# A change to a kernel

A Trainium2 kernel in raw Bass. Each change is traced through the code before it is run; then its result is given, and at the end why.

## The inputs

From the reference program:

~~~python
kernel_name = 'mk_hybrid_d1_jaxref_r4_9d0803'
~~~

The reference program's inputs, by name, type and shape:

~~~text
L0_attn_a_x: float32 [2, 2048, 256]
L0_attn_a_Wq: float32 [256, 256]
L0_attn_a_bq: float32 [256]
L0_attn_a_Wk: float32 [256, 64]
L0_attn_a_bk: float32 [64]
L0_attn_a_Wv: float32 [256, 64]
L0_attn_a_bv: float32 [64]
L0_attn_a_Wo: float32 [256, 256]
L0_attn_a_bo: float32 [256]
L0_attn_b_Wq: float32 [256, 256]
L0_attn_b_Wk: float32 [256, 256]
L0_attn_b_Wv: float32 [256, 256]
L0_attn_b_Wo: float32 [256, 256]
L0_attn_b_Wg1: float32 [256, 16]
L0_attn_b_Wg2: float32 [16, 256]
L0_attn_b_ln_w: float32 [256]
L0_attn_b_ln_b: float32 [256]
L0_ffn_cn_w1: float32 [256, 256]
L0_ffn_cn_b1: float32 [256]
L0_ffn_cn_w2: float32 [256, 128]
L0_ffn_cn_b2: float32 [128]
L0_ffn_cn_w3: float32 [128, 64]
L0_ffn_cn_b3: float32 [64]
L0_ffn_cn_w4: float32 [64, 1]
L0_ffn_cn_b4: float32 [1]
L0_ffn_gc_w1: float32 [256, 128]
L0_ffn_gc_b1: float32 [128]
L0_ffn_gc_w2: float32 [128, 64]
L0_ffn_gc_b2: float32 [64]
L0_ffn_gc_w3: float32 [64, 1]
L0_ffn_gc_b3: float32 [1]
L0_ffn_adaptive_range: float32 [1]
~~~

## The kernel

This version passes the check below. Parts that the changes do not touch are left out, as marked.

~~~python
from contextlib import ExitStack
import numpy as np
import concourse.bass as bass
from concourse import mybir
F32 = mybir.dt.float32
BF16 = mybir.dt.bfloat16
ACT = mybir.ActivationFunctionType
ALU = mybir.AluOpType
AX_X = mybir.AxisListType.X
P = 128
BATCH, SEQ, DIM = 2, 2048, 256
TOKENS = BATCH * SEQ
KT = DIM // P
CH = 512
NCH = TOKENS // CH
HEADS, KV_HEADS, HD = 16, 4, 16
GROUP = HEADS // KV_HEADS
KVD = KV_HEADS * HD
EPS = 1e-5
CPG = SEQ // CH
NKV = BATCH * KV_HEADS
STEPS = NKV * CPG
# ... lines 23 to 28 stand in the diff
ROWS_M = ROWS + 2
STORED = 3 * (KT + 1)
LOADED = 16 * (len(Q_STACK) + len(K_STACK))
BEHIND = 2
GANG = 4
CYCLES = 3
FN = CYCLES * NCH
# ... lines 36 to 39 left out
Y_LAG = 5
LAG = 3
TILES = TOKENS // P
TPB = SEQ // P
HPK = P // HD
def hybrid_block(nc, x, wq, bq, wk, bk, wv, bv, wo, bo, lq, lk, lv, lo, g1, g2, ln_w, ln_b,
                 c1, d1, c2, d2, c3, d3, c4, d4, e1, f1, e2, f2, e3, f3, ar,
                 ident_in, cos_in, sin_in, causal_in, head_in, diag_in, sign_in, out):
    with ExitStack() as ctx:
# ... lines 49 to 52 left out
        q_scr = nc.dram_tensor("q_scr", [STEPS, GROUP, 3, HD, CH], BF16, kind="Internal").ap()
        k_scr = nc.dram_tensor("k_scr", [NKV, 3, HD, SEQ], BF16, kind="Internal").ap()
        o_scr = nc.dram_tensor("o_scr", [STEPS, GROUP, 32, CH], F32, kind="Internal").ap()
        inv_scr = nc.dram_tensor("inv_scr", [STEPS * GROUP, CH], F32, kind="Internal").ap()
        ps = ctx.enter_context(nc.psum_tensor("ps", [P, 8, CH], F32))
        XT = sb("XT", [P, KT, TOKENS])
# ... lines 59 to 62 left out
        pick = sb("pick", [P, GANG, P])
# ... lines 64 to 66 left out
        wo_s = sb("wo_s", [P, KT, DIM])
# ... lines 68 to 82 left out
        sin_s = sb("sin_s", [P, TPB, HD // 2])
        causal = sb("causal", [P, P])
        head = sb("head", [P, HPK])
        diag = sb("diag", [P, HEADS, HD])
        bias = sb("bias", [P, 20])
        BQ, BK, BO, D1, D2, D3, D4, F1, F2, F3, AR, LW, LB, SG = 0, 2, 3, 5, 7, 8, 9, 10, 11, 12, 13, 14, 16, 18
# ... lines 89 to 94 left out
        weights = [
            (wq_s[:], tiled(wq)),
            (wkk_s[:, :, 0:KVD], tiled(wk)), (wkk_s[:, :, KVD:2 * KVD], tiled(wk)), (wv_s[:], tiled(wv)),
            (bias[0:KVD, BK:BK + 1], col(bk)), (bias[KVD:P, BK:BK + 1], col(bk)),
            (bias[:, D2:D2 + 1], col(d2)), (bias[0:64, D3:D3 + 1], col(d3)),
            (bias[:, D4:D4 + 1], col(d4).broadcast_to((P, 1))),
            (bias[:, F1:F1 + 1], col(f1)), (bias[0:64, F2:F2 + 1], col(f2)),
            (bias[:, F3:F3 + 1], col(f3).broadcast_to((P, 1))),
            (bias[:, AR:AR + 1], col(ar).broadcast_to((P, 1))),
            (bias[:, SG:SG + 1], sign_in),
            (bv_s[:], bv.rearrange("(a n) -> a n", a=1).broadcast_to((P, KVD))),
            (wo_s[:], tiled(wo)), (c1_s[:], tiled(c1)), (c2_s[:], tiled(c2)), (c3_s[:], c3),
# ... lines 107 to 115 left out
        for at_, v in ((BQ, bq), (BO, bo), (D1, d1), (LW, ln_w), (LB, ln_b)):
            for kt in range(KT):
                weights.append((bias[:, at_ + kt:at_ + kt + 1], col(v[kt * P:(kt + 1) * P])))
        x_row = sb("x_row", [P, 2, 4, DIM])
        sq = sb("sq", [P, 2, KT, CH])
# ... lines 121 to 126 stand in the diff
        negm = sb("negm", [HD, 2, P], BF16)
        gmc = sb("gmc", [P, KT, NCH])
        gm = sb("gm", [P, KT, BATCH])
        gh1 = sb("gh1", [P, BATCH])
# ... lines 131 to 133 left out
        WORK = 13 * 1024
        work = sb("work", [P, WORK])
        at = [0]
        def take(*shape, dt=F32):
            n = int(np.prod(shape))
            words = n if dt == F32 else n // 2
            ap = work[:, at[0]:at[0] + words]
            at[0] += words
            assert at[0] <= WORK, at[0]
            if dt != F32:
                ap = ap.bitcast(dt)
            names = "abcd"[:len(shape)]
            return ap.rearrange(f"p ({' '.join(names)}) -> p {' '.join(names)}", **dict(zip(names, shape)))
        qkf = take(2, 3, CH)
        part = take(2, 3, 3, CH, dt=BF16)
        projections_end = at[0]
        at[0] = 0
        kb, qb = take(2, SEQ, dt=BF16), take(2, GROUP, CH, dt=BF16)
        vst = take(2, KTILES, 32)
# ... lines 153 to 160 stand in the diff
        at[0] = 0
        y_st8 = take(2, KT, P)
        qk_a, qk_r = take(2, 2 * DIM), take(2, 2 * DIM)
        rt = take(4, 2 * HEADS, HD // 2)
        v_r, gate = take(2, DIM), take(2, DIM)
        k_t, q_t = take(2, KT, P), take(2, KT, P)
        q_x = take(KT, HPK, P)
        e_m = take(HEADS, P)
        s_x = take(HEADS, 32)
        o_t = take(CH)
        o_r, o_n = take(2, DIM), take(2, DIM)
# ... lines 172 to 178 stand in the diff
        var_e = sb("var_e", [P, 2])
        rstd = sb("rstd", [P, 2])
        mhalf = sb("mhalf", [P, 1])
        names = """id_ld w_ld consts cols c_dve x_tr x_eva x_evd ln_mean ln_cent ln_sq ln_var ln_std ln_rec ln_out g_var g_std g_rec g_bc
            p_mm p_act p_res p_mid p_low p_val v_ones kb_ones a_mm a_max a_fin a_tr
            nm_hi nm_lo m_ld qk_mm exp_ok pv_mm o_ev v_st den_ld den_inv inv_st o_norm o_mm
            o_res f_csum f_sum f_g f_ga f_cb f_h1 f_a1 f_h2 f_a2 f_h3 f_a3 f_z f_th f_cs f_tw f_up f_out
# ... lines 186 to 188 left out
        S = {n: sem(n) for n in names}
        (id_ld, w_ld, consts, cols, c_dve, x_tr, x_eva, x_evd, ln_mean, ln_cent, ln_sq, ln_var, ln_std, ln_rec, ln_out, g_var, g_std, g_rec, g_bc,
         p_mm, p_act, p_res, p_mid, p_low, p_val, v_ones, kb_ones, a_mm, a_max, a_fin, a_tr,
         nm_hi, nm_lo, m_ld, qk_mm, exp_ok, pv_mm, o_ev, v_st, den_ld, den_inv, inv_st, o_norm, o_mm,
         o_res, f_csum, f_sum, f_g, f_ga, f_cb, f_h1, f_a1, f_h2, f_a2, f_h3, f_a3, f_z, f_th, f_cs, f_tw, f_up, f_out,
# ... lines 194 to 196 left out
        x_ld, p_st, qa_ld, qb_ld, o_st, o_ld, y_st = (
            [sem(f"{n}{p}") for p in range(2)] for n in ("x_ld", "p_st", "qa_ld", "qb_ld", "o_st", "o_ld", "y_st"))
        def ch(c):
            return slice(c * CH, (c + 1) * CH)
        def kv_of(s):
            return s // (CPG * KV_HEADS) * KV_HEADS + s % KV_HEADS
        def is_tile(m):
            return not isinstance(m, int) or 0 <= m < TILES
# ... lines 205 to 217 left out
        def wait(eng, s, value):
            if not isinstance(value, int) or value > 0:
                eng.wait_ge(s, value)
        block = ctx.enter_context(nc.Block())
        @block.sync
        def _(sp):
            xr = x.rearrange("b (c t p) f -> (b c) p t f", t=4, p=P)
            yr = out.rearrange("b (c t p) f -> (b c) p t f", t=4, p=P)
            sp.dma_start(ident[:], ident_in).then_inc(id_ld, 16)
            share = -(-len(weights) // (NCH - 1))
            for c in range(NCH):
                wait(sp, x_tr, c - 1)
                sp.dma_start(x_row[:, c % 2], xr[c]).then_inc(x_ld[c % 2], 16)
                if c >= 1:
                    for dst, src in weights[(c - 1) * share:c * share]:
                        sp.dma_start(dst, src).then_inc(w_ld, 16)
            def load(q_dst, k_dst, p, s, done):
                done = done[p]
                row = 0
                for first, n in Q_STACK:
                    sp.dma_start(q_dst[row:row + n * HD, p],
                                 q_scr[s, :, 0:n].rearrange("j r d n -> (r d) j n")).then_inc(done, 16)
                    row += n * HD
                row = 0
                for first, n in K_STACK:
                    sp.dma_start(k_dst[row:row + n * HD, p],
                                 k_scr[kv_of(s), first:first + 1].broadcast_to((n, HD, SEQ))).then_inc(done, 16)
                    row += n * HD
            for c in range(NCH):
                b, c4 = c // CPG, c % CPG
                for pt, done in ((0, p_act), (1, p_mid), (2, p_low)):
                    sp.wait_ge(done, c + 1)
                    for kt in range(KT):
                        s = c * KV_HEADS + 2 * kt
                        sp.dma_start(q_scr[s:s + 2, :, pt].rearrange("g j d n -> (g j) d n"),
                                     part[:, c % 2, pt, kt, :]).then_inc(p_st[c % 2], 16)
                    sp.dma_start(k_scr[b * KV_HEADS:(b + 1) * KV_HEADS, pt, :, ch(c4)],
                                 part[0:64, c % 2, pt, 2, :]).then_inc(p_st[c % 2], 16)
                if c == CPG - 1:
                    for p in range(2):
                        sp.wait_ge(p_st[p], 16 * STORED * (c + 1) // 2)
                    for s in (0, 1):
# ... lines 260 to 271 stand in the diff
                load(qb, kb, p, s + 2, qb_ld)
            def refill_max(s, p):
                sp.wait_ge(a_tr, s + 1)
                load(qa, ka, p, s + 2, qa_ld)
            for s in (0, 1):
                load(qb, kb, s, s, qb_ld)
            sp.wait_ge(nm_lo, 1)
            for r in range(2):
                sp.dma_start(qb[ROWS + r:ROWS + r + 1, 0].rearrange("p j n -> p (j n)"), negm[:, r, :]).then_inc(m_ld, 16)
            refill_max(0, 0)
            with sp.Fori(0, STEPS // 2 - 2) as i:
                for p in range(2):
                    leave(2 * i + p, p, True)
                    refill(2 * i + p, p)
                    refill_max(2 * i + p + 1, 1 - p)
            leave(STEPS - 4, 0, True)
            refill(STEPS - 4, 0)
# ... lines 289 to 299 stand in the diff
                    sp.dma_start(a_in[:, c % 2, kt, :],
                                 o_scr[s:s + 2, :, 0:HD, :].rearrange("g j d n -> (g j) d n")).then_inc(o_ld[c % 2], 16)
            def load_inverses(c):
                for kt in range(KT):
                    r = (c * KV_HEADS + 2 * kt) * GROUP
# ... lines 305 to 321 stand in the diff
                sp.dma_start(yr[c], x_row[:, c % 2]).then_inc(y_st[c % 2], 16)
            for p in range(2):
                sp.wait_ge(y_st[p], 16 * NCH // 2)
        @block.tensor
        def _(pe):
            mm = pe.matmul
            def mean(k, c):
                wait(pe, ln_cent, k * NCH + c - 1)
                for kt in range(KT):
                    m = mm(ps[:, 5 + c % 2, :], ones[:], XT[:, kt, ch(c)], start=kt == 0, stop=kt == KT - 1)
                m.then_inc(ln_mean, 1)
            def variance(k, v):
                pe.wait_ge(ln_sq, k * NCH + v + 1)
                wait(pe, ln_std, k * NCH + v)
                for kt in range(KT):
                    m = mm(ps[:, 7, :], ones[:], sq[:, v % 2, kt, :], start=kt == 0, stop=kt == KT - 1)
                m.then_inc(ln_var, 1)
            def gang_variance(k, g):
                pe.wait_ge(ln_sq, k * NCH + GANG * (g + 1))
                wait(pe, g_std, 2 * (k - 1) + g)
                for kt in range(KT):
                    for j in range(GANG):
                        m = mm(ps[32 * j:32 * j + 32, 7, :], ones[:, 0:32], sq_gang[:, j, kt, :],
                               start=kt == 0, stop=kt == KT - 1)
                m.then_inc(g_var, 1)
            def spread_root(k, c):
                g, j = c // GANG, c % GANG
                pe.wait_ge(g_rec, 2 * (k - 1) + g + 1)
                if c >= 2:
                    pe.wait_ge(ln_out, k * NCH + c - 1)
                mm(ps[:, 3 + c % 2, :], pick[:, j, :], rec[:, g, :], start=True, stop=True).then_inc(g_bc, 1)
# ... lines 353 to 358 stand in the diff
                    for c in chunks:
                        spread_root(k, c)
                        if then and c >= 2:
                            then(c - 2)
                means(0, 1, 2, 3, 4)
                gang_variance(k, 0)
                means(5, 6, 7)
                roots(0, 1, 2, 3)
                gang_variance(k, 1)
                if early:
                    early()
                roots(4, 5, 6, 7)
                if then:
                    then(6)
                    then(7)
# ... lines 374 to 384 left out
            def project_chunk(c):
# ... lines 386 to 388 left out
                for n in range(3):
                    for kt in range(KT):
                        w = wq_s[:, kt, n * P:(n + 1) * P] if n < KT else wkk_s[:, kt, :]
                        mm(ps[:, n, :], w, YT[:, kt, ch(c)], start=kt == 0, stop=kt == KT - 1)
                for t in range(4):
                    for kt in range(KT):
                        tok = c * CH + t * P
                        m = mm(ps[:, 3, t * KVD:(t + 1) * KVD], YT[:, kt, tok:tok + P], wv_s[:, kt, :],
# ... lines 397 to 401 left out
            for c in range(NCH + BEHIND):
                if c < NCH:
                    mean(0, c)
# ... lines 405 to 410 left out
            def max_mm(i, p, n):
# ... lines 412 to 415 left out
                if n == 2:
                    wait(pe, nm_lo, s)
                if half == 0:
                    wait(pe, a_max, MAXU * s + u - 1)
                m = mm(ps[:, 2 * (u % 2) + half, :], qa[0:ROWS, p, j, qt * P:(qt + 1) * P],
                       ka[0:ROWS, p, (2 * hk + half) * CH:(2 * hk + half + 1) * CH], start=True, stop=True)
                if half == 1:
                    m.then_inc(a_mm, 1)
# ... lines 424 to 429 stand in the diff
                    pe.wait_ge(exp_ok, UNITS * s + GROUP * (t + 1))
                    if t == 0:
                        pe.wait_ge(v_st, s + 1)
                        wait(pe, o_ev, s)
                    for j in range(GROUP):
                        m = mm(ps[32 * j:32 * j + 32, 7, :], vst[:, p, t, :], prob[:, (GROUP * t + j) % 8, :],
                               start=t == 0, stop=t == KTILES - 1)
                    m.then_inc(pv_mm, 1)
                def maxima(k):
                    n = k + AHEAD
                    if n < MAXMM and ahead >= 1:
                        max_mm(i + p, 1 - p, n)
                    if n >= MAXMM and ahead >= 2:
                        max_mm(i + 1, p, n - MAXMM)
                pe.wait_ge(qb_ld[p], LOADED * (i + 1))
                pe.wait_ge(m_ld, 32 * (s + 1))
                for t in range(KTILES):
                    for j in range(GROUP):
                        u = GROUP * t + j
                        wait(pe, exp_ok, UNITS * s + u - 2)
                        mm(ps[:, 4 + u % 3, :], kb[0:ROWS_M, p, t * P:(t + 1) * P], qb[0:ROWS_M, p, j, :],
                           start=True, stop=True).then_inc(qk_mm, 1)
# ... lines 452 to 457 stand in the diff
            for n in range(MAXMM):
                max_mm(0, 0, n)
            max_transpose(0)
            for n in range(AHEAD):
                max_mm(0, 1, n)
            pe.wait_ge(kb_ones, 1)
            step(0, 0, 2)
            step(0, 1, 2)
            with pe.Fori(1, STEPS // 2 - 1) as i:
                step(i, 0, 2)
# ... lines 468 to 482 stand in the diff
            def feed_forward(k, ready):
                base = k * FN
                def global_net(layer):
                    if layer == 0:
                        pe.wait_ge(f_sum, k + 1)
                        for kt in range(KT):
                            m = mm(ps[:, 5, 0:BATCH], e1_s[:, kt, :], gm[:, kt, :], start=kt == 0, stop=kt == KT - 1)
                    else:
                        pe.wait_ge(f_ga, 3 * k + layer)
                    if layer == 1:
                        m = mm(ps[0:64, 6, 0:BATCH], e2_s[:], gh1[:], start=True, stop=True)
                    if layer == 2:
                        m = mm(ps[:, 5, 0:BATCH], e3_s[:], gh2[0:64, :], start=True, stop=True)
                    m.then_inc(f_g, 1)
                def layers(n, c, has):
                    if has(0):
# ... lines 499 to 504 left out
                        for mt in range(KT):
                            for kt in range(KT):
                                m = mm(ps[:, mt, :], c1_s[:, kt, mt * P:(mt + 1) * P], YT[:, kt, ch(c)],
                                       start=kt == 0, stop=kt == KT - 1)
                        m.then_inc(f_h1, 1)
                    if has(-1):
# ... lines 511 to 513 left out
                        for kt in range(KT):
                            m = mm(ps[:, 2, :], c2_s[:, kt, :], h1[:, (c - 1) % 2, kt, :], start=kt == 0, stop=kt == KT - 1)
                        m.then_inc(f_h2, 1)
                    if has(-2):
# ... lines 518 to 522 left out
                        mm(ps[0:64, 3, :], c3_s[:], h2[:, (c - 2) % 2, :], start=True, stop=True).then_inc(f_h3, 1)
                    if has(-3):
# ... lines 525 to 527 left out
                        mm(ps[:, 4, :], c4_s[0:64, :], h3[0:64, (c - 3) % 2, :], start=True, stop=True).then_inc(f_z, 1)
                def first(n):
                    layers(n, n, lambda d: n + d >= 0)
                layer_norm(2 * k + 1, ready, early=lambda: first(0))
# ... lines 532 to 537 left out
                with pe.Fori(1, CYCLES - 1) as cy:
                    for c in range(NCH):
                        layers(cy * NCH + c, c, lambda d: True)
                for n in range(FN - NCH, FN + LAG):
# ... lines 542 to 547 stand in the diff
                    if half == 0:
                        wait(pe, y_evd, c - 1)
                    else:
                        wait(pe, y_eva, c)
                    for t in (2 * half, 2 * half + 1):
                        for kt in range(KT):
                            tok = c * CH + t * P
# ... lines 555 to 561 stand in the diff
                pe.wait_ge(ln_out, 2 * NCH + c + 1)
                wait(pe, l_hg, c - 1)
                for kt in range(KT):
                    m = mm(ps[0:HD, c % 2, :], g1_s[:, kt, :], YT[:, kt, ch(c)], start=kt == 0, stop=kt == KT - 1)
                m.then_inc(l_hm, 1)
            layer_norm(2, lambda c: pe.wait_ge(f_out, c + 1), gate_inner)
# ... lines 568 to 570 left out
            def project_qk(n, p):
                pe.wait_ge(l_ys, n + 1)
                wait(pe, l_silu, n)
                for kt in range(KT):
                    m = mm(ps[:, 0, :], y_st8[:, p, kt, :], lqk_s[:, kt, :], start=kt == 0, stop=kt == KT - 1)
                m.then_inc(l_qk, 1)
            def project_vg(n, p):
                wait(pe, l_v, n)
                wait(pe, l_gate, n)
                for kt in range(KT):
                    mm(ps[:, 1, 0:DIM], y_st8[:, p, kt, :], lv_s[:, kt, :], start=kt == 0, stop=kt == KT - 1)
                mm(ps[:, 1, DIM:2 * DIM], hg_tile[:, p, :], g2_s[:], start=True, stop=True).then_inc(l_vg, 1)
# ... lines 583 to 591 left out
            def energy(n, p, quarter):
# ... lines 593 to 597 left out
                mm(ps[:, 3 + half, :], k_t[:, p, kt, :], q_x[:, kt, 4 * half:4 * half + 4, :],
                   start=True, stop=True).then_inc(l_e, 1)
            def attend(n, p, first):
# ... lines 601 to 608 left out
                for g in range(4):
                    for j in range(4):
                        h = 4 * g + j
                        m = mm(ps[32 * j:32 * j + HD, 6, g * P:(g + 1) * P], v_r[:, p, h * HD:(h + 1) * HD], e_m[:, h, :],
                               start=False, stop=g == 3, skip_group_check=True)
                m.then_inc(l_o, 1)
                for kt in range(KT):
                    m = mm(ps[:, 5, kt * P:(kt + 1) * P], qk_r[:, p, DIM + kt * P:DIM + (kt + 1) * P],
# ... lines 617 to 633 left out
            def out_proj(n, p):
# ... lines 635 to 637 left out
                for mt in range(KT):
                    for kt in range(KT):
                        m = mm(ps[:, 7, mt * P:(mt + 1) * P], lo_s[:, kt, mt * P:(mt + 1) * P], on_t[:, p, kt, :],
                               start=kt == 0, stop=kt == KT - 1)
                m.then_inc(l_w, 1)
            def pipeline(n, p, place):
                if is_tile(n):
                    energy(n, p, 0)
# ... lines 646 to 656 stand in the diff
                if is_tile(n):
                    attend(n, p, isinstance(n, int) and n % TPB == 0)
                if is_tile(n - 2):
                    out_proj(n - 2, p)
                if is_tile(n - 1):
                    norm_turn(n - 1, 1 - p)
            project_qk(0, 0)
            project_qk(1, 1)
# ... lines 665 to 670 left out
            feed_forward(1, lambda c: pe.wait_ge(l_x, 4 * (c + 1)))
            for c in range(NCH + LAG - Y_LAG, NCH):
                rows_again(c)
        @block.scalar
        def _(act):
            fn = act.activation
            for c in range(NCH):
                act.wait_ge(x_tr, c + 1)
                act.copy(XT[:, 0, ch(c)], ps[:, 2 * (c % 2), :]).then_inc(x_eva, 1)
            def squares(k, c, dst):
                act.wait_ge(ln_cent, k * NCH + c + 1)
                fn(dst, YT[:, :, ch(c)], ACT.Square).then_inc(ln_sq, 1)
            def root(v):
                act.wait_ge(ln_var, v + 1)
                wait(act, ln_rec, v - 1)
                fn(std[:, v % 2, :], ps[:, 7, :], ACT.Sqrt, bias=eps[:]).then_inc(ln_std, 1)
            def layer_norm(k):
                for g in range(NCH // GANG):
                    for j in range(GANG):
                        squares(k, GANG * g + j, sq_gang[:, j])
                    act.wait_ge(g_var, 2 * (k - 1) + g + 1)
                    fn(std[:, g, :], ps[:, 7, :], ACT.Sqrt, bias=eps[:]).then_inc(g_std, 1)
# ... lines 693 to 717 left out
            def step(i, p):
                s = 2 * i + p
                for t in range(KTILES):
                    for j in range(GROUP):
# ... lines 722 to 725 left out
                        fn(prob[:, u % 8, :], ps[:, 4 + u % 3, :], ACT.Exp, scale=HD ** -0.5).then_inc(exp_ok, 1)
                act.wait_ge(pv_mm, KTILES * (s + 1))
                wait(act, o_st[p], 16 * i)
# ... lines 729 to 735 left out
            def feed_forward(k):
                base = k * FN
                def global_net(layer):
                    act.wait_ge(f_g, 3 * k + layer + 1)
                    if layer == 0:
                        fn(gh1[:], ps[:, 5, 0:BATCH], ACT.Gelu, bias=bias[:, F1:F1 + 1], scale=1.0 / SEQ).then_inc(f_ga, 1)
                    if layer == 1:
                        fn(gh2[0:64, :], ps[0:64, 6, 0:BATCH], ACT.Gelu, bias=bias[0:64, F2:F2 + 1]).then_inc(f_ga, 1)
                    if layer == 2:
                        fn(gth[:], ps[:, 5, 0:BATCH], ACT.Tanh, bias=half_b[:, 1:2], scale=0.5).then_inc(f_ga, 1)
                def layers(n, c, has):
                    if has(0):
                        act.wait_ge(f_h1, base + n + 1)
                        if has(-2):
                            act.wait_ge(f_h2, base + n - 1)
                        for mt in range(KT):
                            m = fn(h1[:, c % 2, mt, :], ps[:, mt, :], ACT.Gelu, bias=bias[:, D1 + mt:D1 + mt + 1])
                        m.then_inc(f_a1, 1)
                    if has(-1):
                        act.wait_ge(f_h2, base + n)
                        if has(-3):
                            act.wait_ge(f_h3, base + n - 2)
                        fn(h2[:, (c - 1) % 2, :], ps[:, 2, :], ACT.Gelu, bias=bias[:, D2:D2 + 1]).then_inc(f_a2, 1)
                    if has(-2):
                        act.wait_ge(f_h3, base + n - 1)
                        if has(-4):
                            act.wait_ge(f_z, base + n - 3)
                        fn(h3[0:64, (c - 2) % 2, :], ps[0:64, 3, :], ACT.Gelu, bias=bias[0:64, D3:D3 + 1]).then_inc(f_a3, 1)
                    if has(-3):
                        act.wait_ge(f_z, base + n - 2)
                        fn(th[:, (c - 3) % NCH, :], ps[:, 4, :], ACT.Tanh, bias=half_b[:, 0:1], scale=0.5).then_inc(f_th, 1)
                for n in range(NCH):
                    layers(n, n, lambda d: n + d >= 0)
                    if GLOBAL_AT <= n < GLOBAL_AT + 3:
                        global_net(n - GLOBAL_AT)
                with act.Fori(1, CYCLES - 1) as cy:
                    for c in range(NCH):
                        layers(cy * NCH + c, c, lambda d: True)
                for n in range(FN - NCH, FN + LAG):
                    layers(n, n % NCH, lambda d: n + d < FN)
                    if k == 1 and n >= FN - NCH + Y_LAG:
                        out_rows(n - (FN - NCH + Y_LAG))
            def out_rows(c):
                act.wait_ge(y_tr, 2 * c + 1)
# ... lines 780 to 785 stand in the diff
                act.copy(h_g[:, ch(c)], ps[0:HD, c % 2, :]).then_inc(l_hg, 1)
            def queries_keys(n, p):
                act.wait_ge(l_qk, n + 1)
                wait(act, l_rope, n - 1)
# ... lines 790 to 803 left out
            def affine(n, p):
                act.wait_ge(l_y, n + 1)
                wait(act, l_w, n - 1)
                for kt in range(KT):
                    m = fn(on_t[:, p, kt, :], ps[:, 2, kt * P:(kt + 1) * P], ACT.Identity,
                           bias=bias[:, LB + kt:LB + kt + 1], scale=bias[:, LW + kt:LW + kt + 1])
                m.then_inc(l_ye, 1)
            def pipeline(n, p, place):
                if is_tile(n + 2):
                    queries_keys(n + 2, p)
                if is_tile(n + 1):
                    turned(n + 1, 1 - p)
                    values_gate(n + 1, 1 - p)
                if is_tile(n):
# ... lines 818 to 820 left out
                if is_tile(n - 1):
# ... lines 822 to 827 left out
            layer_norm(3)
            feed_forward(1)
            for c in range(NCH + LAG - Y_LAG, NCH):
                out_rows(c)
        @block.vector
        def _(dve):
# ... lines 834 to 836 left out
            dve.memset(vals[:, :, :, HD:32], 1.0).then_inc(v_ones, 1)
            for c in range(NCH):
                dve.wait_ge(x_tr, c + 1)
                dve.tensor_copy(XT[:, 1, ch(c)], ps[:, 2 * (c % 2) + 1, :]).then_inc(x_evd, 1)
            def centre(k, c):
                dve.wait_ge(ln_mean, k * NCH + c + 1)
                dve.tensor_tensor(YT[:, :, ch(c)], XT[:, :, ch(c)],
                                  ps[:, 5 + c % 2:6 + c % 2, :].broadcast_to((P, KT, CH)),
                                  ALU.subtract).then_inc(ln_cent, 1)
            def scale(v):
                dve.wait_ge(ln_std, v + 1)
                wait(dve, ln_out, v - 1)
                dve.reciprocal(rec[:, v % 2, :], std[:, v % 2, :]).then_inc(ln_rec, 1)
                dve.wait_ge(ln_sq, v + 1)
                dve.wait_ge(ln_rec, v + 1)
                dve.tensor_tensor(YT[:, :, ch(v)], YT[:, :, ch(v)],
                                  rec[:, v % 2:v % 2 + 1, :].broadcast_to((P, KT, CH)),
                                  ALU.mult).then_inc(ln_out, 1)
            def scale_spread(k, v):
                dve.wait_ge(g_bc, (k - 1) * NCH + v + 1)
                dve.tensor_tensor(YT[:, :, ch(v)], YT[:, :, ch(v)],
                                  ps[:, 3 + v % 2:4 + v % 2, :].broadcast_to((P, KT, CH)),
                                  ALU.mult).then_inc(ln_out, 1)
# ... lines 860 to 869 stand in the diff
                def scales(*chunks):
# ... lines 871 to 878 stand in the diff
                        chunk_sum(k, v)
                inverses(1)
                for c in range(4, NCH):
                    scales(c)
                    if sums:
                        chunk_sum(k, c - 2)
                if sums:
                    chunk_sum(k, NCH - 2)
                    chunk_sum(k, NCH - 1)
            def residue(c):
                p, b = c % 2, c // CPG
                dve.wait_ge(p_mm, c + 1)
                dve.tensor_tensor(vals[:, b * KV_HEADS:(b + 1) * KV_HEADS, 4 * (c % CPG):4 * (c % CPG) + 4, 0:HD]
                                  .rearrange("p g t d -> p t g d"),
                                  ps[:, 3, 0:4 * KVD].rearrange("p (t g d) -> p t g d", t=4, g=KV_HEADS),
                                  bv_s[:].rearrange("p (a g d) -> p a g d", a=1, g=KV_HEADS).broadcast_to((P, 4, KV_HEADS, HD)),
                                  ALU.add).then_inc(p_val, 1)
# ... lines 896 to 905 left out
            for c in range(NCH + BEHIND + 1):
                if c < NCH:
                    centre(0, c)
# ... lines 909 to 916 left out
            dve.tensor_copy(pick[:], ident[:].rearrange("p (j a n) -> p j a n", j=GANG, a=1)[:, :, :, 0]
                            .broadcast_to((P, GANG, P))).then_inc(cols, 1)
            dve.tensor_scalar(half_b[:, 0:1], bias[:, D4:D4 + 1], 0.5, None, ALU.mult)
            dve.tensor_scalar(half_b[:, 1:2], bias[:, F3:F3 + 1], 0.5, None, ALU.mult)
            dve.tensor_tensor(coup[:, 0:1], bias[:, AR:AR + 1], bias[:, SG:SG + 1], ALU.mult).then_inc(c_dve, 1)
            dve.wait_ge(c_dve, 1)
            dve.tensor_scalar(coup[:, 1:2], coup[:, 0:1], 0.3, None, ALU.mult)
            dve.tensor_scalar(coup[:, 2:3], bias[:, SG:SG + 1], 0.1, None, ALU.mult)
            dve.tensor_scalar(coup[:, 3:4], coup[:, 0:1], 0.7, None, ALU.mult).then_inc(c_dve, 1)
            def maxima(s):
# ... lines 927 to 934 left out
                wait(dve, m_ld, 32 * s)
                turned = ps[0:MAXU // 2, 2, 0:P]
                dve.tensor_scalar(negm[:, 0, :], turned, -1.0, None, ALU.mult).then_inc(nm_hi, 1)
                dve.wait_ge(nm_hi, s + 1)
                dve.scalar_tensor_tensor(out=negm[:, 1, :], in0=turned, scalar=-1.0, in1=negm[:, 0, :],
                                         op0=ALU.mult, op1=ALU.subtract).then_inc(nm_lo, 1)
            maxima(0)
# ... lines 942 to 967 stand in the diff
                dve.tensor_reduce(gm[:], gmc[:].rearrange("p k (b c) -> p k b c", b=BATCH), AX_X, ALU.add).then_inc(f_sum, 1)
                dve.wait_ge(f_ga, 3 * k + 3)
                dve.tensor_scalar(cb[:], gth[:], coup[:, 3:4], coup[:, 2:3], ALU.mult, ALU.add).then_inc(f_cb, 1)
                dve.wait_ge(f_cb, k + 1)
                def update(n, c):
                    p, b = c % 2, c // CPG
                    dve.wait_ge(f_th, base + n + 1)
                    dve.tensor_scalar(cs[:, p, :], th[:, c, :], coup[:, 1:2], cb[:, b:b + 1], ALU.mult, ALU.add).then_inc(f_cs, 1)
                    dve.wait_ge(f_cs, base + n + 1)
                    dve.tensor_tensor(tw[:, p, 0, :], cs[:, p, :], YT[:, 1, ch(c)], ALU.mult)
                    dve.tensor_tensor(tw[:, p, 1, :], cs[:, p, :], YT[:, 0, ch(c)], ALU.mult).then_inc(f_tw, 1)
                    dve.wait_ge(f_tw, base + n + 1)
                    dve.tensor_tensor(YT[:, 0, ch(c)], YT[:, 0, ch(c)], tw[:, p, 0, :], ALU.add)
                    dve.tensor_tensor(YT[:, 1, ch(c)], YT[:, 1, ch(c)], tw[:, p, 1, :], ALU.subtract).then_inc(f_up, 1)
                with dve.Fori(0, CYCLES - 1) as cy:
                    for c in range(NCH):
                        update(cy * NCH + c, c)
                for c in range(NCH):
                    update(FN - NCH + c, c)
                    dve.wait_ge(f_up, base + FN - NCH + c + 1)
# ... lines 988 to 1000 stand in the diff
            def rope(n, p, t):
                dve.wait_ge(l_silu, n + 1)
                wait(dve, l_s, n - 1)
                wait(dve, l_t, n - 1)
# ... lines 1005 to 1007 left out
                co = cos_s[:, bass.ds(t, 1), :].broadcast_to((P, 2 * HEADS, HD // 2))
                si = sin_s[:, bass.ds(t, 1), :].broadcast_to((P, 2 * HEADS, HD // 2))
# ... lines 1010 to 1014 left out
                dve.tensor_tensor(rb, rt[:, 2], rt[:, 3], ALU.add).then_inc(l_rope, 1)
# ... lines 1016 to 1031 left out
            def state(n, reset):
                dve.wait_ge(l_s, n + 1)
                dve.wait_ge(l_o, n + 1)
                if reset:
                    dve.memset(s_x[:, :, 0:HD], 0.0).then_inc(l_sx, 1)
                else:
                    dve.tensor_tensor(s_x[:, :, 0:HD], ps[:, 5, 0:DIM].rearrange("p (h d) -> p h d", h=HEADS),
                                      diag[:], ALU.mult).then_inc(l_sx, 1)
            def gated(n, p):
                dve.wait_ge(l_gate, n + 1)
                dve.wait_ge(l_ot, n + 1)
                dve.scalar_tensor_tensor(out=o_r[:, p, :].rearrange("p (h d) -> p h d", h=HEADS),
                                         in0=gate[:, p, :].rearrange("p (h d) -> p h d", h=HEADS), scalar=1.0,
                                         in1=ps[:, 7, :].rearrange("p (h r) -> p h r", r=32)[:, :, 0:HD],
                                         op0=ALU.add, op1=ALU.mult).then_inc(l_r, 1)
                dve.wait_ge(l_r, n + 1)
                dve.bn_stats(stats[:], o_r[:, p, :]).then_inc(l_bn, 1)
            def variance(n, p):
                dve.bn_aggr(mv[:, p, :], stats[:]).then_inc(l_mv, 1)
                dve.wait_ge(l_mv, n + 1)
                dve.tensor_scalar(var_e[:, p:p + 1], mv[:, p, 1:2], EPS, None, ALU.add).then_inc(l_ve, 1)
# ... lines 1053 to 1057 left out
            def residual(n):
                dve.wait_ge(l_w, n + 1)
                dve.tensor_tensor(XT[:, :, bass.ds(n * P, P)], XT[:, :, bass.ds(n * P, P)],
                                  ps[:, 7, 0:DIM].rearrange("p (k n) -> p k n", k=KT), ALU.add).then_inc(l_x, 1)
# ... lines 1062 to 1091 left out
        def _(pool):
# ... lines 1093 to 1095 left out
            pool.memset(kb[ROWS:ROWS_M], 1.0).then_inc(kb_ones, 1)
# ... lines 1097 to 1168 left out
~~~

## The check

Each version is built for the chip and then run in the instruction-level simulator with its race detector on. The run must end, and the outputs must be finite and agree with the reference within bounds. A version can fail by a data race, a semaphore race, a deadlock, NaN or inf, wrong values, a read of memory that it has not written, or a refusal by the build. The simulator fills memory that was never written with NaN and refuses most reads of bytes that still belong to an earlier tile.

## Change 1, to the kernel above

~~~diff
--- before.py
+++ after.py
@@ -23,6 +23,7 @@
 KTILES = SEQ // P
 UNITS = KTILES * GROUP
 MAXU = GROUP * (CH // P) * 2
+EARLY = (STEPS - KV_HEADS) * GROUP
 Q_STACK = ((0, 3), (0, 2), (0, 1))
 K_STACK = ((0, 3), (1, 2), (2, 1))
 ROWS = 6 * HD
@@ -121,6 +122,7 @@
         std = sb("std", [P, 2, CH])
         rec = sb("rec", [P, 2, CH])
         vals = sb("vals", [P, NKV, KTILES, 32])
+        den, den_last = rec[:, 0, :], rec[:, 1, :]
         o_sb = sb("o_sb", [P, 2, CH])
         mx = sb("mx", [P, MAXU])
         mxq = sb("mxq", [P, MAXU // 2])
@@ -153,8 +155,8 @@
         prob = take(8, CH)
         assert at[0] >= projections_end
         ka, qa = take(2, SEQ, dt=BF16), take(2, GROUP, CH, dt=BF16)
-        at[0] = 0
-        a_in, a_inv, den = take(2, KT, CH), take(2, KT, CH), take(CH)
+        at[0] = WORK - 2 * SEQ
+        a_in, a_inv = take(2, KT, CH), take(2, KT, CH)
         at[0] = 0
         h1, h2, h3 = take(2, KT, CH), take(2, CH), take(2, CH)
         th, cs, tw = take(NCH, CH), take(2, CH), take(2, KT, CH)
@@ -172,7 +174,7 @@
         on_t = take(2, KT, P)
         hg_tile = sb("hg_tile", [HD, 2, P])
         h_g = vals[0:HD].rearrange("p a b c -> p (a b c)")
-        at[0] = WORK - GANG * KT * CH
+        at[0] = GANG * KT * CH
         sq_gang = take(GANG, KT, CH)
         stats = sb("stats", [P, 6])
         mv = sb("mv", [P, 2, 2])
@@ -260,12 +262,14 @@
                         load(qa, ka, s, s, qa_ld)
             for p in range(2):
                 sp.wait_ge(p_st[p], 16 * STORED * NCH // 2)
+            def next_maxima(s, p):
+                sp.wait_ge(nm_lo, s + 2)
+                for r in range(2):
+                    sp.dma_start(qb[ROWS + r:ROWS + r + 1, 1 - p].rearrange("p j n -> p (j n)"),
+                                 negm[:, r, :]).then_inc(m_ld, 16)
             def leave(s, p, more):
                 if more:
-                    sp.wait_ge(nm_lo, s + 2)
-                    for r in range(2):
-                        sp.dma_start(qb[ROWS + r:ROWS + r + 1, 1 - p].rearrange("p j n -> p (j n)"),
-                                     negm[:, r, :]).then_inc(m_ld, 16)
+                    next_maxima(s, p)
                 sp.wait_ge(o_ev, s + 1)
                 sp.dma_start(o_scr[s].rearrange("j r n -> (j r) n"), o_sb[:, p, :]).then_inc(o_st[p], 16)
             def refill(s, p):
@@ -289,11 +293,7 @@
             refill_max(STEPS - 3, 1)
             leave(STEPS - 3, 1, True)
             refill(STEPS - 3, 1)
-            leave(STEPS - 2, 0, True)
-            leave(STEPS - 1, 1, False)
-            for p in range(2):
-                sp.wait_ge(o_st[p], 16 * STEPS // 2)
-            sp.dma_start(den, o_scr[:, :, HD, :].rearrange("s j n -> (s j) n")).then_inc(den_ld, 16)
+            den_rows = o_scr[:, :, HD, :].rearrange("s j n -> (s j) n")
             def load_sums(c):
                 for kt in range(KT):
                     s = c * KV_HEADS + 2 * kt
@@ -305,17 +305,32 @@
                     sp.dma_start(a_inv[:, c % 2, kt, :],
                                  inv_scr[r:r + 2 * GROUP, :].rearrange("j (a n) -> j a n", a=1)
                                  .broadcast_to((2 * GROUP, HD, CH))).then_inc(o_ld[c % 2], 16)
-            load_sums(0)
-            load_sums(1)
+            for p in range(2):
+                sp.wait_ge(o_st[p], 16 * (STEPS // 2 - 1))
+            sp.dma_start(den[0:EARLY], den_rows[0:EARLY]).then_inc(den_ld, 16)
+            next_maxima(STEPS - 2, 0)
+            for c in (0, 1):
+                load_sums(c)
             sp.wait_ge(den_inv, 1)
-            sp.dma_start(inv_scr, den).then_inc(inv_st, 16)
+            sp.dma_start(inv_scr[0:EARLY], den[0:EARLY]).then_inc(inv_st, 16)
             sp.wait_ge(inv_st, 16)
-            load_inverses(0)
-            load_inverses(1)
-            for c in range(2, NCH):
+            for c in (0, 1):
+                load_inverses(c)
+            leave(STEPS - 2, 0, False)
+            for c in range(2, NCH - 1):
                 sp.wait_ge(o_mm, c - 1)
                 load_sums(c)
                 load_inverses(c)
+            leave(STEPS - 1, 1, False)
+            for p in range(2):
+                sp.wait_ge(o_st[p], 16 * STEPS // 2)
+            sp.dma_start(den_last[0:P - EARLY], den_rows[EARLY:P]).then_inc(den_ld, 16)
+            sp.wait_ge(o_mm, NCH - 2)
+            load_sums(NCH - 1)
+            sp.wait_ge(den_inv, 2)
+            sp.dma_start(inv_scr[EARLY:P], den_last[0:P - EARLY]).then_inc(inv_st, 16)
+            sp.wait_ge(inv_st, 32)
+            load_inverses(NCH - 1)
             for c in range(NCH):
                 sp.wait_ge(y_eva, c + 1)
                 sp.wait_ge(y_evd, c + 1)
@@ -353,6 +368,8 @@
             def layer_norm(k, ready, then=None, early=None):
                 def means(*chunks):
                     for c in chunks:
+                        if k == 2 and c < NCH + LAG - Y_LAG:
+                            continue
                         ready(c)
                         mean(k, c)
                 def roots(*chunks):
@@ -424,6 +441,16 @@
             def max_transpose(s):
                 pe.wait_ge(a_fin, s + 1)
                 pe.transpose(ps[0:MAXU // 2, 2, 0:P], mxq[:], ident[:]).then_inc(a_tr, 1)
+            def out_projection(c):
+                if c == 0:
+                    pe.wait_ge(nm_lo, STEPS)
+                pe.wait_ge(o_norm, c + 1)
+                wait(pe, o_res, c - 1)
+                for mt in range(KT):
+                    for kt in range(KT):
+                        m = mm(ps[:, 2 * (c % 2) + mt, :], wo_s[:, kt, mt * P:(mt + 1) * P], a_in[:, c % 2, kt, :],
+                               start=kt == 0, stop=kt == KT - 1)
+                m.then_inc(o_mm, 1)
             def step(i, p, ahead):
                 s = 2 * i + p
                 def sums(t):
@@ -452,6 +479,8 @@
                         if u == MAXMM - AHEAD + TURN and ahead >= 1:
                             max_transpose(s + 1)
                         maxima(u)
+                        if ahead == 0 and u % 8 == 7 and u // 8 >= 1:
+                            out_projection(u // 8 - 1)
                     if t >= 1:
                         sums(t - 1)
                 sums(KTILES - 1)
@@ -468,15 +497,6 @@
                 step(i, 1, 2)
             step(STEPS // 2 - 1, 0, 1)
             step(STEPS // 2 - 1, 1, 0)
-            pe.wait_ge(nm_lo, STEPS)
-            for c in range(NCH):
-                pe.wait_ge(o_norm, c + 1)
-                wait(pe, o_res, c - 1)
-                for mt in range(KT):
-                    for kt in range(KT):
-                        m = mm(ps[:, 2 * (c % 2) + mt, :], wo_s[:, kt, mt * P:(mt + 1) * P], a_in[:, c % 2, kt, :],
-                               start=kt == 0, stop=kt == KT - 1)
-                m.then_inc(o_mm, 1)
             pe.wait_ge(exp_ok, UNITS * STEPS)
             pe.wait_ge(cols, 3)
             pe.wait_ge(o_ev, STEPS)
@@ -542,6 +562,9 @@
                     layers(n, n % NCH, lambda d: n + d < FN)
                     if k == 1 and n >= FN - NCH + Y_LAG:
                         rows_again(n - (FN - NCH + Y_LAG))
+                    if k == 0 and n >= FN - NCH + Y_LAG:
+                        pe.wait_ge(f_out, n - (FN - NCH + Y_LAG) + 1)
+                        mean(2, n - (FN - NCH + Y_LAG))
             def rows_again(c):
                 pe.wait_ge(f_out, NCH + c + 1)
                 for half in range(2):
@@ -555,7 +578,11 @@
                             m = pe.transpose(ps[:, 5 + (2 * c + half) % 3, (t % 2) * DIM + kt * P:(t % 2) * DIM + (kt + 1) * P],
                                              XT[:, kt, tok:tok + P], ident[:])
                     m.then_inc(y_tr, 1)
-            feed_forward(0, lambda c: pe.wait_ge(o_res, c + 1))
+            def x1_ready(c):
+                if c == NCH - 1:
+                    out_projection(c)
+                pe.wait_ge(o_res, c + 1)
+            feed_forward(0, x1_ready)
             pe.wait_ge(f_th, FN)
             pe.wait_ge(f_ga, 3)
             def gate_inner(c):
@@ -646,11 +673,11 @@
                     energy(n, p, 1)
                 if is_tile(n - 1):
                     rows(n - 1)
+                if is_tile(n + 2):
+                    project_qk(n + 2, p)
                 if is_tile(n):
                     energy(n, p, 2)
                     energy(n, p, 3)
-                if is_tile(n + 2):
-                    project_qk(n + 2, p)
                 if is_tile(n + 1):
                     turn(n + 1, 1 - p)
                     project_vg(n + 1, 1 - p)
@@ -780,6 +807,7 @@
                 wait(act, y_st[c % 2], 16 * (c // 2))
                 act.copy(x_row[:, c % 2, 0:2].rearrange("p a b -> p (a b)"), ps[:, 5 + 2 * c % 3, :]).then_inc(y_eva, 1)
             feed_forward(0)
+            act.wait_ge(f_cs, FN)
             layer_norm(2)
             for c in range(NCH):
                 act.wait_ge(l_hm, c + 1)
@@ -860,10 +888,13 @@
             def chunk_sum(k, v):
                 dve.wait_ge(ln_out, k * NCH + v + 1)
                 dve.tensor_reduce(gmc[:, :, v:v + 1], YT[:, :, ch(v)], AX_X, ALU.add).then_inc(f_csum, 1)
-            def layer_norm(k, sums):
+            def layer_norm(k, sums, before={}, centred=0):
                 def centres(*chunks):
                     for c in chunks:
-                        centre(k, c)
+                        if c in before:
+                            before[c]()
+                        if c >= centred:
+                            centre(k, c)
                 def inverses(g):
                     dve.wait_ge(g_std, 2 * (k - 1) + g + 1)
                     dve.reciprocal(rec[:, g, :], std[:, g, :]).then_inc(g_rec, 1)
@@ -871,8 +902,11 @@
                     for c in chunks:
                         scale_spread(k, c)
                 centres(0, 1, 2, 3, 4, 5)
-                inverses(0)
+                if not before:
+                    inverses(0)
                 centres(6, 7)
+                if before:
+                    inverses(0)
                 scales(0, 1, 2, 3)
                 if sums:
                     for v in range(2):
@@ -942,26 +976,31 @@
             with dve.Fori(1, STEPS) as s:
                 maxima(s)
             dve.wait_ge(den_ld, 16)
-            dve.reciprocal(den, den).then_inc(den_inv, 1)
-            for c in range(NCH):
+            dve.reciprocal(den[0:EARLY], den[0:EARLY]).then_inc(den_inv, 1)
+            def normalised(c):
                 dve.wait_ge(o_ld[c % 2], 16 * 2 * KT * (c // 2 + 1))
                 dve.tensor_tensor(a_in[:, c % 2], a_in[:, c % 2], a_inv[:, c % 2], ALU.mult).then_inc(o_norm, 1)
+            def add_attention(c):
+                dve.wait_ge(o_mm, c + 1)
+                for kt in range(KT):
+                    m = dve.scalar_tensor_tensor(out=XT[:, kt, ch(c)], in0=ps[:, 2 * (c % 2) + kt, :],
+                                                 scalar=bias[:, BO + kt:BO + kt + 1], in1=XT[:, kt, ch(c)],
+                                                 op0=ALU.add, op1=ALU.add)
+                m.then_inc(o_res, 1)
+            for c in range(NCH - 1):
+                normalised(c)
                 if c >= 1:
-                    v = c - 1
-                    dve.wait_ge(o_mm, v + 1)
-                    for kt in range(KT):
-                        m = dve.scalar_tensor_tensor(out=XT[:, kt, ch(v)], in0=ps[:, 2 * (v % 2) + kt, :],
-                                                     scalar=bias[:, BO + kt:BO + kt + 1], in1=XT[:, kt, ch(v)],
-                                                     op0=ALU.add, op1=ALU.add)
-                    m.then_inc(o_res, 1)
-            dve.wait_ge(o_mm, NCH)
-            for kt in range(KT):
-                m = dve.scalar_tensor_tensor(out=XT[:, kt, ch(NCH - 1)], in0=ps[:, 2 * ((NCH - 1) % 2) + kt, :],
-                                             scalar=bias[:, BO + kt:BO + kt + 1], in1=XT[:, kt, ch(NCH - 1)],
-                                             op0=ALU.add, op1=ALU.add)
-            m.then_inc(o_res, 1)
-            dve.wait_ge(o_res, NCH)
-            layer_norm(1, True)
+                    add_attention(c - 1)
+            add_attention(NCH - 2)
+            dve.wait_ge(o_res, NCH - 1)
+            def last_inverses():
+                dve.wait_ge(den_ld, 32)
+                dve.reciprocal(den_last[0:P - EARLY], den_last[0:P - EARLY]).then_inc(den_inv, 1)
+            def last_chunk():
+                normalised(NCH - 1)
+                add_attention(NCH - 1)
+                dve.wait_ge(o_res, NCH)
+            layer_norm(1, True, {4: last_inverses, NCH - 1: last_chunk})
             def feed_forward(k):
                 base = k * FN
                 dve.wait_ge(f_csum, (k + 1) * NCH)
@@ -988,13 +1027,16 @@
                     dve.tensor_tensor(XT[:, :, ch(c)], XT[:, :, ch(c)], YT[:, :, ch(c)], ALU.add).then_inc(f_out, 1)
                     if k == 1 and c >= 2:
                         out_rows(c - 2)
+                    if k == 0 and c >= 2:
+                        dve.wait_ge(f_out, c - 1)
+                        centre(2, c - 2)
             def out_rows(c):
                 dve.wait_ge(y_tr, 2 * c + 2)
                 wait(dve, y_st[c % 2], 16 * (c // 2))
                 dve.tensor_copy(x_row[:, c % 2, 2:4].rearrange("p a b -> p (a b)"), ps[:, 5 + (2 * c + 1) % 3, :]).then_inc(y_evd, 1)
             feed_forward(0)
             dve.wait_ge(f_out, NCH)
-            layer_norm(2, False)
+            layer_norm(2, False, centred=NCH - 2)
             def halves(ap):
                 v = ap.rearrange("p (h a e) -> p h a e", a=2, e=HD // 2)
                 return v[:, :, 0, :], v[:, :, 1, :]
~~~

### Trace

1. The hunks, in order.
 - `EARLY = (32-4)*4 = 112`.
 - `den`, `den_last` become `rec[:, 0, :]`, `rec[:, 1, :]`.
 - `a_in`, `a_inv` move to the top of `work`.
 - `sq_gang` moves to word 4096.
 - SP: `next_maxima` is split from `leave`. Denominators and inverses go in two batches (`den_ld`, `den_inv`, `inv_st`), with the loads of `a_in` started before the last steps leave.
 - PE: LN2 means 0..5 move into the FFN tail (banks 5, 6). `out_projection` 0..6 moves into step 31 and chunk 7 into `x1_ready` (banks 0..3). `project_qk` moves before energy quarters 2 and 3.
 - ACT: `wait_ge(f_cs, FN)` before LN2.
 - DVE: `normalised`/`add_attention`, the LN1 `before` hooks, and LN2 centres 0..5 early.

2. Layout of `work`, in words. kb 0..2048, qb 2048..4096, vst 4096..5120, prob 5120..9216, ka 9216..11264, qa 11264..13312. `WORK - 2*SEQ` = 9216, so `a_in` lies on ka and `a_inv` on qa, ending at exactly 13312. The assertion `at[0] <= WORK` holds. FFN: h1, h2, h3 0..4096, th 4096..8192, cs 8192..9216, tw 9216..11264. `sq_gang` is 4096..8192, exactly th. `den_last[0:16]` and `den[0:112]` both start at partition 0, legal for DVE and DMA.

3. Can `load_sums(0)` overwrite ka/qa still being read by max matmuls? Before it SP runs `next_maxima(30, 0)`, which waits `nm_lo >= 32`. That is DVE's output for step 31, behind the last max matmul and transpose. `step(15,1,0)` has `ahead == 0`, so it issues none. qb, vst and prob are untouched by these loads. Closed.

4. Does SP wait for something DVE gives only later? `o_st[p] >= 240` means 15 stores per parity, steps 0..29, issued by `leave(29,...)`. `den[0:112]` needs steps 0..27. `maxima(31)` needs `m_ld >= 992`, reached after `leave(29,1,True)`. DVE then reaches `den_ld >= 16`. PE needs `m_ld >= 1024` for step 31, and `next_maxima(30,0)` gives it with no wait on step 31. Closed.

5. Step 31 on PE: u = 15, 23, 31, 39, 47, 55, 63 give chunks 0..6. Chunk 0 needs `o_norm >= 1`: sums and inverses of chunk 0 put `o_ld[0]` at 64, all before `leave(30,0,False)`. That leave waits `o_ev >= 31`. Step 30's PV matmuls were issued before step 31 and ACT evacuates them before exponentials of step 31. Middle trip c=3: SP waits `o_mm >= 2`, loads; DVE wants `o_ld[1] >= 128`. Chunk 6: SP waits `o_mm >= 5`, loads slot 0 to 256, DVE makes `o_norm` 7, PE waits `o_res >= 5`, supplied after `normalised(5)`. SP reaches `leave(31)` only afterwards. No cycle.

6. PSUM in step 31: the projections use banks 0..3, scores 4..6, PV 7. Could DVE still read maxima in 0..3? `if c == 0: pe.wait_ge(nm_lo, STEPS)` closes it. Chunk c reuses the banks of c-2 after `o_res >= c-1`.

7. The last chunk. SP waits both `o_st` at 256, loads rows 112..127 into rec slot 1, waits `o_mm >= 6` before refilling slot 1 of `a_in`, then `den_inv >= 2`, stores, `inv_st >= 32`, loads inverses. Could `den_ld` 16 be met by mixed increments? The second load follows `o_mm` values that depend on DVE passing 16. Closed.

8. LN1 order: DVE centres 0..3, `last_inverses`, 4, 5, 6, `last_chunk`, 7. PE means 0..4, gang variance 0, means 5, 6, then `out_projection(7)`. The variance needs ACT squares 0..3 only. Mean 6 needs `ln_cent >= 13`, centre 4. Centre 6 needs mean 6, already ahead of projection 7. `o_norm` 8 then comes, projection 7 runs, `o_res` 8 releases mean 7. No cycle, and `inverses(0)` is deferred, with PE asking for `g_rec` only in `roots`.

9. Does LN1 overwrite den or bank 3 too early? `inverses(0)` and `inverses(1)` follow `last_chunk`, whose `o_ld` wait lies behind `inv_st >= 32`, so both store DMAs have read rec. `spread_root(1,0)` writes bank 3 after PE waited `o_res >= 8`, so `add_attention(7)` has read it. LN0's reads of rec precede `nm_lo` on DVE's queue.

10. `sq_gang` in LN1 lies on vst and prob. ACT waits `pv_mm >= 16*32` before leaving its step, so PE's reads ended. In LN2 it lies on th. ACT's new wait `f_cs >= 24` covers every read of th by the `cs` instruction. ACT leaves each gang after `g_var`, so FFN writes to th and linear-attention writes from 4096 up do not meet PE's variance reads by ACT's hand. In LN3 `ln_cent >= 25` lies behind DVE's final residuals, whose `l_w` waits consume the attention chain.

11. Early LN2. PE n = 21..26 gives chunks 0..5; the skip is `c < 6`; DVE c = 2..7 centres 0..5; `centred=6`. Counts agree. First trip: DVE c=2 needs `f_th >= 19` (z at n=21) and mean 0, after n=21 with `f_out >= 1`. Middle: mean 2 at n=23 needs `f_out >= 3` and `ln_cent >= 17`, both from DVE c=2. Last: mean 5 at n=26 needs `f_out >= 6`; DVE c=7 wants z of n=26 and then mean 5. No cycle.

12. YT chunk v is overwritten by centre after `f_out >= v+1`; its last FFN projection precedes its final `f_th`. Bank 5 was read by ACT in `global_net`, while `pe.wait_ge(f_ga, 3)` now follows the means. Is that open? DVE passes `f_ga >= 3` before any update, and PE waits `f_out >= 1`. Closed.

13. `project_qk(n+2)` before quarters 2 and 3: bank 0 is guarded by `l_silu >= n+2`, from ACT's previous iteration. It also waits `l_ys >= n+3`, which a Pool line left out gives. Slot p of `y_st8` was released by `project_vg(n)` in the previous iteration. Whether Pool stages that tile ahead of work waiting on quarter 3 of tile n stands in omitted lines; the printed lines show no cycle.

14. No fault follows from the printed lines. The riskiest new access is the `a_in` load over ka/qa during attention, closed by `sp.wait_ge(nm_lo, s + 2)`. The residual doubt is Pool's unseen order in step 13. The forecast is a pass.

Verdict before the run: it passes the check (chance of passing: 82 in 100).

### Result

The version passed the check.

## Why change 1 passed

A near version failed with a data race:

~~~text
RaceCondition: Single-core race (core 0)
WRITE(work) without proper synchronization with prior op READ(work) which is DVE instruction #1357, but this WRITE is only synchronized with DVE instructions through #1356.
Prior Instruction I-8056 : DVE TensorScalarPtr wait:S[f_th]>=22 out=[dt.float32@work_set+8704:[[13312, 128], [1, 512]]] in=[dt.float32@work_set+6656:[[13312, 128], [1, 512]], dt.float32@coup_set+1:[[4, 128], [1, 1]], dt.float32@cb_set+1:[[2, 128], [1, 1]]] op0=AluOpType.mult reverse0=False op1=AluOpType.add reverse1=False apply_transpose=False is_tensor_scalar_addr=False is_scalar_tensor_tensor=False is_tensor_tensor_scan=False negate_second_output=False  update:S[f_cs]++1
[cut]
~~~

From that version to this one:

~~~diff
--- before.py
+++ after.py
@@ -674,9 +674,9 @@
                 if is_tile(n - 1):
                     rows(n - 1)
+                if is_tile(n + 2):
+                    project_qk(n + 2, p)
                 if is_tile(n):
                     energy(n, p, 2)
                     energy(n, p, 3)
-                if is_tile(n + 2):
-                    project_qk(n + 2, p)
                 if is_tile(n + 1):
                     turn(n + 1, 1 - p)
@@ -808,4 +808,5 @@
                 act.copy(x_row[:, c % 2, 0:2].rearrange("p a b -> p (a b)"), ps[:, 5 + 2 * c % 3, :]).then_inc(y_eva, 1)
             feed_forward(0)
+            act.wait_ge(f_cs, FN)
             layer_norm(2)
             for c in range(NCH):
~~~

The tightest place is the gang of squares in the third layer norm. `sq_gang` now starts at word 4096, exactly where `th` starts, and square j covers `th` chunks 2j and 2j+1. The change also moves `centre(2, c - 2)` into the tail of the DVE update loop, so `ln_cent` no longer shows that all of `th` has been read.

The message names the read: word 6656 is `th` chunk 5, waiting `f_th` >= 22, in the update of n = 21. Square 2 writes words 6144 to 7168 and waits only `ln_cent` >= 19, which is `centre(2, 2)`. DVE issues that centre just before the update of chunk 5, which fits "only synchronized with DVE instructions through #1356". The writer is cut from the message; it is likely ACT's `Square` of chunk 2.

Square 3 over chunks 6 and 7 has the same gap by the code. Squares 0 and 1 do not.

The rule comes from the code and the message: a writer must be ordered after the last reader of the bytes. `act.wait_ge(f_cs, FN)` does this, since `f_cs` reaches 24 only after all 24 reads of `th` in the first feed-forward. Before the change, `sq_gang` lay at 9216 and every centre followed `f_out` >= 8.

The trace in hindsight. The forecast was right. Step 10 decided it: it puts `sq_gang` on `th` and closes the overlap with `f_cs >= 24`, the line the near version lacks. It did not say that `ln_cent` alone leaves chunks 5 to 7 unordered, and step 14 ranked the `a_in` load over ka/qa as riskier. Step 13 rested on left-out Pool lines for `l_ys`; the pass settles that doubt for the simulator, as well as the slots and waits of the moved `project_qk`. Any behaviour on a chip is not run.

To carry over. When a scratch buffer is moved onto another and the producer of its wait is hoisted into an earlier loop, compute for each slice which reads of the old buffer come after that increment, and require that the writer is ordered after the last of them.
